# A change to a kernel

A Trainium2 kernel in Tile. Each change is traced through the code before it is run; then its result is given, and at the end why.

## The inputs

The reference program's inputs, by name, type and shape:

~~~text
x: float32 [128, 64, 128]
adj: float32 [128, 64, 64]
L0_gnn_W1: float32 [128, 64]
L0_gnn_b1: float32 [128]
L0_gnn_W2: float32 [128, 128]
L0_gnn_b2: float32 [128]
L0_gnn_Wa: float32 [128, 128]
L0_gnn_Wd1: float32 [128, 128]
L0_gnn_bd1: float32 [128]
L0_gnn_Wd2: float32 [128, 128]
L0_gnn_bd2: float32 [128]
L1_gnn_W: float32 [128, 128]
L1_gnn_b_lin: float32 [128]
L1_gnn_att_w1: float32 [128, 256]
L1_gnn_att_b1: float32 [128]
L1_gnn_att_w2: float32 [1, 128]
L1_gnn_att_b2: float32 [1]
L1_gnn_mlp_w1: float32 [128, 256]
L1_gnn_mlp_b1: float32 [128]
L1_gnn_mlp_w2: float32 [128, 128]
L1_gnn_mlp_b2: float32 [128]
L2_gnn_W: float32 [128, 128]
L2_gnn_b: float32 [128]
L3_gnn_W_msg: float32 [256, 128]
L3_gnn_W_upd: float32 [256, 128]
~~~

## The kernel

This version passes the check below. Parts that the changes do not touch are left out, as marked.

~~~python
import math
from contextlib import ExitStack
import numpy as np
import concourse.bass as bass
import concourse.tile as tile
from concourse import mybir
from concourse.masks import make_identity
from concourse._compat import with_exitstack
F32 = mybir.dt.float32
U32 = mybir.dt.uint32
I32 = mybir.dt.int32
AF = mybir.ActivationFunctionType
# ... lines 13 to 16 left out
NP = 4
GROUPS = B // (2 * NP)
P = 128
# ... lines 20 to 37 left out
def dense_stack(ctx: ExitStack, tc: tile.TileContext, ins, out: bass.AP):
    nc = tc.nc
    PSUM = bass.MemoryType.PSUM
    const = ctx.enter_context(tc.tile_pool(name="const", bufs=1))
    pers = ctx.enter_context(tc.tile_pool(name="pers", bufs=2))
    l0 = ctx.enter_context(tc.tile_pool(name="l0", bufs=2))
    wide = ctx.enter_context(tc.tile_pool(name="wide", bufs=1))
    edge = ctx.enter_context(tc.tile_pool(name="edge", bufs=1))
    tiny = ctx.enter_context(tc.tile_pool(name="tiny", bufs=2))
    pbig = ctx.enter_context(tc.tile_pool(name="pbig", bufs=3, space=PSUM))
    psm = ctx.enter_context(tc.tile_pool(name="psm", bufs=2, space=PSUM))
    dram = ctx.enter_context(tc.tile_pool(name="dram", bufs=1, space=bass.MemoryType.DRAM))
    V, S, G, T = nc.vector, nc.scalar, nc.gpsimd, nc.tensor
    def bl(ap, n):
        return ap.unsqueeze(len(ap.shape)).to_broadcast([*ap.shape, n])
    def bm(ap, n):
        return ap.unsqueeze(1).to_broadcast([ap.shape[0], n, ap.shape[1]])
# ... lines 55 to 72 left out
    def row(name, dst=None):
# ... lines 74 to 77 left out
    def transposed(src, dst, rows=P):
# ... lines 79 to 81 left out
    def weight_t(ap, name, dst=None):
# ... lines 83 to 99 left out
    b2s = column("L0_gnn_b2")
# ... lines 101 to 122 left out
    hb = row("L1_gnn_b_lin")
# ... lines 124 to 160 left out
    def wtile(name, bufs=None):
        return wide.tile([P, NP, D], F32, name=name, tag=name, **({"bufs": bufs} if bufs else {}))
    def etile(name, bufs=1):
        return edge.tile([P, NP, N], F32, name=name, tag=name, bufs=bufs)
# ... lines 165 to 180 left out
    def reduce_d(dst, src):
        V.tensor_reduce(dst, src, AX.X, ALU.add)
# ... lines 183 to 215 left out
    def act(func, *args, **kw):
        if func in (AF.Exp, AF.Ln):
            if state["set"] != "log":
                S.preload_act_table_set("natural_log_exp_and_others")
            state["set"] = "log"
        elif func in (AF.Silu, AF.Tanh):
            if state["set"] != "silu":
                S.preload_act_table_set("silu_and_others")
            state["set"] = "silu"
        elif func in (AF.Sqrt, AF.Sigmoid):
            state["set"] = func
        S.activation(*args[:2], func, **kw)
# ... lines 228 to 244 left out
    def layer0(g, st):
        x = st["x"]
        xm, tmp, rstd = wtile("a0"), wtile("a1"), ttile("rstd0")
# ... lines 248 to 252 left out
        T.matmul(flat(pt), lhsT=waT, rhs=flat(hT), start=True, stop=True)
        evac(rfT, pt)
        def gaussians(b):
            e = l0.tile([P, 2048], F32, name="e", tag="e")
            rows = adj_d[2 * NP * g + b].rearrange("(h i) j -> h (i j)", h=2)
# ... lines 258 to 262 left out
        def first(b, k, e):
            ra = l0.tile([P, 2, 512], F32, name="ra", tag="ra", bufs=3)
# ... lines 265 to 269 left out
            pre = pbig.tile([P, 2, 512], F32, name="big", tag="big")
# ... lines 271 to 273 left out
            ex = l0.tile([P, 2, 512], F32, name="ex", tag="ex")
            softplus_1(ex, pre, b1)
            return ra, pre, ex
        def second(b, k, ra, pre, ex):
            sp = l0.tile([P, 2, 512], F32, name="sp", tag="sp", bufs=3)
            softplus_2(sp, pre, b1, ex)
            wf = pbig.tile([P, 2, 512], F32, name="big", tag="big")
# ... lines 281 to 302 left out
        T.matmul(flat(pre), lhsT=wd1T, rhs=flat(yT), start=True, stop=True)
        ex = wtile("a1")
# ... lines 305 to 323 left out
    def proj_scale(v, tmp, hn, sc):
        n2 = ttile("ps_n2")
# ... lines 326 to 330 left out
    def layer1_nodes(st):
        x1 = st["x1"]
        xm, tmp, rstd = wtile("b0"), wtile("b1"), ttile("rstd1")
        layernorm(x1, xm, rstd, tmp)
        h1, hT = wtile("b2"), wtile("b3")
# ... lines 336 to 338 left out
        mx = wtile("b0")
        evac(mx, pairs_mm(hT, lambda p: wlinT))
        yield
        n2, mhb = ttile("n2", 2, NP), ttile("mhb")
# ... lines 343 to 366 left out
        xx, xy, ca, cc = (ttile(n) for n in ("xx", "xy", "ca", "cc"))
# ... lines 368 to 376 left out
        hn, sc = ttile("hn"), ttile("sc")
        proj_scale(mx, tmp, hn, sc)
        yield
        hh, h2, beta = wtile("hh", 2), ttile("h2"), ttile("beta")
# ... lines 381 to 402 left out
        T.matmul(flat(pt), lhsT=ones, rhs=flat(hsq), start=True, stop=True)
# ... lines 404 to 406 left out
        e1, e2, e3, e4, bR = (etile(n) for n in ("e1", "e2", "e3", "e4", "bR"))
# ... lines 408 to 446 left out
        st.update(hh=hh, h2=h2, beta=beta, U=U, Sx=Sx, qT=qT, qn=qn, pn=pn, pq=pq, xself=xself)
        yield
    def layer1_edges(st):
        U, Sx, qT, pq = st["U"], st["Sx"], st["qT"], st["pq"]
        att = st["att"] = etile("att", 2)
# ... lines 452 to 472 left out
                pre = pbig.tile([P, 2, 512], F32, name="big", tag="big")
# ... lines 474 to 489 left out
    def rest(g, st):
        x1, adj, att, hh, h2, xself = (st[n] for n in ("x1", "adj", "att", "hh", "h2", "xself"))
# ... lines 492 to 497 left out
        act(AF.Sigmoid, att, att, bias=ab2)
# ... lines 499 to 515 left out
        T.matmul(flat(pt), lhsT=m1aT, rhs=flat(xsT), start=True, stop=False)
        T.matmul(flat(pt), lhsT=m1bT, rhs=flat(supT), start=False, stop=True)
        act(AF.Silu, hid, pt, bias=mb1)
        G.tensor_tensor(xself, xself, bm(mb2, NP), ALU.add)
        u, tmp, tmp2 = wtile("d3"), wtile("d1"), wtile("d2")
# ... lines 521 to 537 left out
        xy, ca, cc = ttile("d_xy"), ttile("d_ca"), ttile("d_cc")
# ... lines 539 to 547 left out
        hn, sc = ttile("d_hn"), ttile("d_sc")
# ... lines 549 to 571 left out
        xm, tmp, rstd = wtile("d0"), wtile("d1"), ttile("rstd2")
# ... lines 573 to 577 left out
        V.reciprocal(dn, dn)
# ... lines 579 to 583 left out
        reduce_d(deg, adjT)
# ... lines 585 to 587 left out
        G.tensor_tensor(x2, x2, bm(b2g, NP), ALU.add)
# ... lines 589 to 592 left out
        xm, tmp, rstd = wtile("d0"), wtile("d1"), ttile("rstd3")
# ... lines 594 to 599 left out
        V.reciprocal(rdeg, rdeg)
# ... lines 601 to 626 left out
    with tc.manual_schedule(engines={mybir.EngineType.Activation}):
        sts = [load(0), load(1)]
        interleave(layer0(0, sts[0]), steps0, nothing, 0)
        interleave(layer0(1, sts[1]), steps0, layer1_nodes(sts[0]), nodes1)
        for g in range(GROUPS):
# ... lines 632 to 634 left out
            interleave(layer1_edges(sts[g]), steps1,
                       layer1_nodes(sts[g + 1]) if g + 1 < GROUPS else nothing, nodes1)
# ... lines 637 to 639 left out
BLOCKS = [[(8, 0, 64, 0)], [(8, 0, 64, 8)],
          [(20, 0, 1, 16), (13, 1, 4, 16), (8, 5, 8, 16), (6, 13, 7, 16), (4, 20, 15, 16),
           (2, 35, 13, 16)]]
WIDTHS = [sum(k * n for k, _, n, _ in c) for c in BLOCKS]
OFFS = [sum(WIDTHS[:i]) for i in range(len(WIDTHS))]
SLOTS = sum(WIDTHS)
# ... lines 646 to 648 left out
LN2_HALF = float(0.5 * np.log(2.0))
ROOT_HALF = float(np.sqrt(0.5))
M_MAX = 40.0
PE, DVE, ACT, POOL = "PE", "DVE", "ACT", "POOL"
LATENCY = {PE: 0.17, DVE: 0.1, ACT: 0.1, POOL: 0.1}
HOP = 0.05
# ... lines 655 to 660 left out
def about(engine, op, args, kw):
# ... lines 662 to 670 left out
    n = max(elements(x) for x in (out, *args[1:3]) if hasattr(x, "shape"))
    if engine == DVE:
        each = {"reciprocal": 0.0063, "tensor_scalar": 0.00052, "tensor_copy": 0.00052}
        return 0.065 + each.get(op, 0.00105) * n
    if engine == ACT:
        more = 0.12 if "accum_out" in kw else 0.09 if hasattr(kw.get("scale"), "shape") else 0
# ... lines 677 to 710 stand in the diff
        self.engine, self.name, self.weave = engine, name, weave
    def __getattr__(self, op):
        f = getattr(self.engine, op)
        def issue(*args, **kw):
            if self.weave.now is not None:
                self.weave.ran(self.name, about(self.name, op, args, kw))
            kw.pop("share", None)
            return f(*args, **kw)
        return issue
class Stream:
    def __init__(self, gen, t, rank, tail):
        self.gen, self.t, self.rank, self.engine, self.tokens = gen, t, rank, None, {}
        self.late = iter(LATE.get(gen.__name__ + "2" * tail, ()))
# ... lines 724 to 727 left out
def on(engine, *takes, after=(), table=None):
    return engine, takes, after, table
class Weave:
    def __init__(self):
        self.free = {e: 0.0 for e in (PE, DVE, ACT, POOL)}
        self.now, self.table = None, None
        self.streams, self.rings, self.events = [], {}, {}
    def ring(self, bufs, *names):
        for name in names:
            self.rings[name] = (bufs, [])
# ... lines 738 to 743 left out
    def add(self, gen, rank=None, tail=False):
        rank = self.now.rank if rank is None else rank
        self.streams.append(Stream(gen, self.now.t if self.now else 0.0, rank, tail))
    def event(self, *key):
        self.events[key] = self.now.t
    def token(self, name):
        return self.now.tokens[name].pop()
    def release(self, name, token=None):
        token = self.now.tokens[name].pop(0) if token is None else token
        self.rings[name][1][token] = self.now.t
    def shared(self, name, n):
        token, left = self.token(name), [n]
        def user():
            left[0] -= 1
            if not left[0]:
                self.release(name, token)
        return user
    def begin(self, s):
        engine, takes, after, table = s.want
        t = max(self.free[engine], s.t + (HOP if s.engine not in (engine, None) else 0))
        if table not in (None, self.table):
            return None
        for key in after:
# ... lines 767 to 778 stand in the diff
        scalar.preload_act_table_set({"log": "natural_log_exp_and_others",
                                      "silu": "silu_and_others"}[table])
        self.free[ACT] += 1.3
    def step(self):
        ready = [(t, s.key, k) for k, s in enumerate(self.streams) if (t := self.begin(s)) is not None]
# ... lines 784 to 792 left out
        for name in s.want[1]:
            used = self.rings[name][1]
            s.tokens.setdefault(name, []).append(len(used))
            used.append(None)
        s.go_on()
        if s.want is None:
# ... lines 799 to 802 left out
def sparse_stack(ctx: ExitStack, tc: tile.TileContext, ins, out: bass.AP, flag):
    nc = tc.nc
    PSUM = bass.MemoryType.PSUM
# ... lines 806 to 808 left out
    edge = ctx.enter_context(tc.tile_pool(name="s_edge", bufs=2))
    dense = ctx.enter_context(tc.tile_pool(name="s_dense", bufs=1))
    tiny = ctx.enter_context(tc.tile_pool(name="s_tiny", bufs=1))
    pbig = ctx.enter_context(tc.tile_pool(name="s_pbig", bufs=3, space=PSUM))
    psm = ctx.enter_context(tc.tile_pool(name="s_psm", bufs=1, space=PSUM))
    w = Weave()
    V, S, G, T = (Timed(e, name, w) for e, name in ((nc.vector, DVE), (nc.scalar, ACT),
                                                    (nc.gpsimd, POOL), (nc.tensor, PE)))
# ... lines 817 to 819 left out
    def bm(ap, n):
        return ap.unsqueeze(1).to_broadcast([ap.shape[0], n, ap.shape[1]])
# ... lines 822 to 864 left out
    V.tensor_scalar(last_d, bm(ident2, NP), last, None, ALU.mult)
    slot_k = const.tile([P, SLOTS + SLOTS % 2], BF, name="slot_k")
    slot_r = const.tile([P, SLOTS + SLOTS % 2], BF, name="slot_r")
    for c, blocks in enumerate(BLOCKS):
        at = OFFS[c]
        for k, r0, n, k0 in blocks:
            ki = edge.tile([P, 1024], I32, name="ex", tag="ex", bufs=3)
            G.iota(ki[:, 0:k * n].rearrange("q (n k) -> q n k", n=n), [[0, n], [1, k]], base=k0 - 128,
                   channel_multiplier=0)
            V.tensor_copy(slot_k[:, at:at + k * n], ki[:, 0:k * n])
            V.tensor_copy(slot_r[:, at:at + k * n].rearrange("q (n k) -> q n k", n=n),
                          bl(ident2[:, r0:r0 + n], k))
            at += k * n
# ... lines 878 to 882 left out
        dst = const.tile([P, P], F32, name="r_" + name)
# ... lines 884 to 889 left out
    def weight_t(ap, name, dst=None):
        raw = raw_tile()
        nc.sync.dma_start(out=raw, in_=ap)
        if dst is None:
# ... lines 894 to 911 left out
    b2s = column("L0_gnn_b2")
    ps = psm.tile([P, 512], F32, name="sm", tag="sm")
    T.matmul(ps[:, 0:1], lhsT=w2T, rhs=nln2[:, 0:1], start=True, stop=True)
    V.tensor_tensor(b2s, ps[:, 0:1], b2s, ALU.add)
# ... lines 916 to 936 left out
    hb = row("L1_gnn_b_lin")
    hb2 = raw_tile()
    hbn = const.tile([P, 4], F32, name="hbn")
    V.tensor_tensor(hb2, hb, hb, ALU.mult)
# ... lines 941 to 945 left out
    V.reciprocal(hbn[:, 2:3], hbn[:, 0:1])
    V.tensor_tensor(hbn[:, 1:2], hbn[:, 1:2], hbn[:, 2:3], ALU.mult)
    V.tensor_scalar(hb, hb, hbn[:, 1:2], None, ALU.mult)
    V.tensor_tensor(hb2, hb, hb, ALU.mult)
# ... lines 950 to 957 left out
    for k, dst in enumerate((wsu, wru)):
# ... lines 959 to 962 left out
        T.matmul(ps[:, :P], lhsT=rawT, rhs=wupd[:, 1, :], start=True, stop=True)
        V.tensor_copy(dst, ps[:, :P])
    idb = bm(ident2, NP)
    degs = const.tile([P, GROUPS, NP], F32, name="degs")
    places = const.tile([P, GROUPS, NP], F32, name="places")
# ... lines 968 to 974 stand in the diff
    def evac(dst, src):
        S.copy(dst, src)
    def wtile(name, bufs=None):
        return wide.tile([P, NP, D], F32, name=name, tag=name, **({"bufs": bufs} if bufs else {}))
    def etile(name, bufs=1):
# ... lines 980 to 988 left out
    def big():
        return pbig.tile([P, 2, 512], F32, name="big", tag="big")
# ... lines 991 to 1001 left out
    def graphs_mm(pt, lhsT, rhs):
        for p in range(NP):
            for h in HALF:
                T.matmul(pt[h, p, :], lhsT=lhsT[h, p, :], rhs=rhs[h, p, :], start=True, stop=True)
    def by_graph(lhsT, rhs):
        pt, n = big(), rhs.shape[-1]
        for p in range(NP):
            for b, h in enumerate(HALF):
# ... lines 1010 to 1012 left out
    def reduce_d(dst, src):
        V.tensor_reduce(dst, src, AX.X, ALU.add)
    def scaled(dst, src, col):
        V.tensor_tensor(dst, src, bl(col, D), ALU.mult)
# ... lines 1017 to 1020 left out
            V.bn_aggr(mv[:, p, :], raw[:, p, :])
    def power(dst, src, e):
        G.tensor_tensor(dst, src, exps[e][:, 0:elements(src)], ALU.pow)
    def normed_act(dst, x, r, shift):
        for p in range(NP):
            act(dst[:, p, :], x[:, p, :], AF.Relu, bias=shift[:, p:p + 1], scale=r[:, p:p + 1])
# ... lines 1027 to 1032 stand in the diff
                                   ALU.mult, ALU.add)
    def normed(dst, x, mv, r):
        V.tensor_tensor(dst, x, bl(mv[:, :, 0], D), ALU.subtract)
        V.scalar_tensor_tensor(dst, dst, 0.0, bl(r, D), ALU.max, ALU.mult)
    def series(r, z, mask, poly):
        V.tensor_scalar(poly, z, 1.0 / 7, None, ALU.mult)
# ... lines 1039 to 1043 left out
    def root(dst, src, e):
        act(dst, src, AF.Ln)
        act(dst, dst, AF.Exp, scale=e)
    def artanh_over(r, s, hn):
        E, ef, num, den, q = (ttile(f"ah{k}") for k in range(5))
        V.tensor_scalar(E, s, -ROOT_HALF, ROOT_HALF, ALU.mult, ALU.add)
        V.reciprocal(E, E)
# ... lines 1051 to 1059 left out
        V.reciprocal(den, den)
# ... lines 1061 to 1067 left out
        V.reciprocal(den, hn)
        V.tensor_tensor(r, q, den, ALU.mult)
    def part(t, at, k, n):
        return t[:, :, at:at + k * n].rearrange("q p (n k) -> q p n k", n=n)
    def blocks_of(c):
        at = 0
        for k, r0, n, _ in BLOCKS[c]:
            yield at, k, r0, n
            at += k * n
    def spread(dst, a, coef, c):
        for at, k, r0, n in blocks_of(c):
            V.tensor_tensor(part(dst, at, k, n), part(a, at, k, n), bl(coef[:, :, r0:r0 + n], k),
                            ALU.mult)
    def gather(dst, a, c):
        for at, k, r0, n in blocks_of(c):
            V.tensor_reduce(dst[:, :, r0:r0 + n], part(a, at, k, n), AX.X, ALU.add)
    BLOCK_OF = [(c, p) for c in range(2) for p in (slice(0, 2), slice(2, 4))] + [(2, slice(0, NP))]
    def slot_tile(name, c, prs, bufs=2):
        W, n = WIDTHS[c], prs.stop - prs.start
        t = edge.tile([P, NP * WIDTHS[2]], F32, name=name, tag=name, bufs=bufs)
        return t[:, 0:n * W].rearrange("q (p w) -> q p w", w=W)
    def prior(*keys):
        return [k for k in keys if k[1] >= 0]
    def load(g, st):
# ... lines 1092 to 1097 left out
        st["x_used"], st["adj_used"] = w.token("x"), w.token("adj")
        w.now.t += 5
        w.event("load", g)
    def order(g, st):
        yield on(DVE, "xp", "adjT", "oh", after=prior(("load", g), ("order", g - 1)))
        for name in ("xp", "adjT", "oh"):
            st[name + "_used"] = w.token(name)
# ... lines 1105 to 1108 left out
        reduce_d(deg, mask)
# ... lines 1110 to 1119 left out
        reduce_d(place, more)
        V.tensor_tensor(perm, bm(ranks, NP), bl(place, N), ALU.is_equal)
# ... lines 1122 to 1126 left out
        xp = st["xp"] = wtile("xp", 2)
        evac(xp, pt)
        w.release("sm")
        def normed_x():
            yield on(DVE, "a0", "rf")
            st["rf_used"] = w.token("rf")
            raw, mv, sr = ttile("o_raw", NP, 6), ttile("o_mv", NP, 2), ttile("sr", bufs=2)
            bn(mv, raw, xp)
# ... lines 1135 to 1140 left out
            G.tensor_tensor(h, xp, bl(mv[:, :, 0], D), ALU.subtract)
            yield on(POOL)
            G.tensor_tensor(xp, xp, bm(bd2s, NP), ALU.add)
# ... lines 1144 to 1154 left out
            st["rf"] = wtile("a2")
            evac(st["rf"], pt)
            w.release("sm")
            w.event("rf", g)
        w.add(normed_x())
# ... lines 1160 to 1184 left out
        for c in range(3):
            for at, k, r0, n in blocks_of(c):
                yield on(DVE)
                at += OFFS[c]
                ks = slot_k[:, at:at + k * n].rearrange("q (n k) -> q n k", n=n)
                V.tensor_tensor(part(oh, at, k, n), bl(pos[:, :, r0:r0 + n], k),
                                ks.unsqueeze(1).to_broadcast([P, NP, n, k]), ALU.is_equal)
        yield on(DVE, after=[("rf", g)])
        w.event("order", g)
# ... lines 1194 to 1207 left out
        T.matmul(flat(pt)[:, 0:1], lhsT=ones, rhs=over[:, 0:1], start=True, stop=True)
        V.tensor_copy(flag, pt[:, 0, 0:1])
    def layer0(g, st):
        yield on(DVE, "ys", after=prior(("order", g), ("layer0", g - 1), ("va1", g - 2)))
        oh, adjT, rf, sr = st["oh"], st["adjT"], st["rf"], st["sr"]
# ... lines 1213 to 1219 stand in the diff
            at, W, n = OFFS[c], WIDTHS[c], prs.stop - prs.start
            weights = slot_tile("va", c, prs, 3)
            spread(weights, oh[:, prs, at:at + W], adjT[:, prs, :], c)
            used = w.shared("va", n + n // 2)
            factors = []
            w.add(squares(c, prs, weights, factors, used), tail=c == 2)
            two = {}
            for k in range(0, n, 2):
                w.add(duo(c, prs.start + k, k, weights, factors, used, two), tail=c == 2)
            if c == 2:
                for q in range(2):
                    yield on(DVE, after=[("l0two", g, p) for p in (2 * q, 2 * q + 1)])
                    gather(ys[2][:, 4 * q:4 * q + 4, :], two[q][0], c)
                    w.release("two", two[q][1])
                w.event("l0", g, 2, 0)
        def squares(c, prs, weights, factors, used):
            for k in range(prs.stop - prs.start):
                yield on(ACT, *(["va2"] if k == 0 else []))
                if k == 0:
                    factors += [slot_tile("va2", c, prs), w.shared("va2", prs.stop - prs.start)]
                p = prs.start + k
# ... lines 1241 to 1261 stand in the diff
            sl = big()
            for j, side in ((0, HALF), (1, HALF[::-1])):
                for b, rows in enumerate(HALF):
                    T.matmul(sl[side[b], b, 0:W], lhsT=ones[rows, 0:N], rhs=weights[rows, k + j, :],
                             start=True, stop=True, share=0.62)
            used()
            yield on(ACT)
            e = edge.tile([P, 2, 512], F32, name="e", tag="e", bufs=2)
            act(e[:, :, 0:W], sl[:, :, 0:W], AF.Square, bias=noff)
            w.release("big")
            yield on(ACT, table="log")
            act(e[:, :, 0:W], e[:, :, 0:W], AF.Exp, scale=COEFF)
            done = w.shared("e", 2)
            for j, side in ((0, HALF), (1, HALF[::-1])):
                w.add(filter_of(c, p + j, k + j, e, side, factors, done, two), tail=c == 2)
        def filter_of(c, p, k, e, side, factors, done, two):
            W = WIDTHS[c]
            yield on(PE, "big", "ex", table="log")
            pre = big()
# ... lines 1281 to 1287 stand in the diff
            w.release("big")
# ... lines 1289 to 1311 stand in the diff
                w.event("l0", g, c, p)
            else:
                w.event("l0two", g, p)
            w.release("ex")
        for c, prs in BLOCK_OF:
            w.add(weights_of(c, prs), tail=c == 2)
        yield on(DVE, after=[("va0", g, c, prs.start) for c, prs in BLOCK_OF])
        w.event("va0", g)
        yield on(DVE, after=[("l0log", g, c, p) for c in range(3) for p in range(NP)])
        w.event("layer0_log", g)
        yield on(DVE, after=[("l0", g, c, p) for c in range(2) for p in range(NP)] + [("l0", g, 2, 0)])
        w.release("rf", st["rf_used"])
        w.event("layer0", g)
    def mobius(ca, cc, xx, xy, y2):
        den = ttile("den")
        V.tensor_scalar(ca, xy, 2.0, 1.0, ALU.mult, ALU.add)
        V.tensor_tensor(den, xx, y2, ALU.mult)
        V.tensor_tensor(den, den, ca, ALU.add)
        V.tensor_tensor(ca, ca, y2, ALU.add)
        V.tensor_scalar(den, den, 1e-15, None, ALU.max)
        V.reciprocal(den, den)
        V.tensor_tensor(ca, ca, den, ALU.mult)
        V.tensor_scalar(cc, xx, -1.0, 1.0, ALU.mult, ALU.add)
        V.tensor_tensor(cc, cc, den, ALU.mult)
    def layer1_nodes(g, st):
        yield on(PE, "sm", "a0", "a1", after=prior(("layer0", g), ("nodes", g - 1)))
        ys, xp = st["ys"], st["xp"]
        spn, ex = wtile("a0"), wtile("a1")
        pt = bank()
        pre = flat(pt)
        T.matmul(pre, lhsT=wd1T, rhs=flat(ys[0]), start=True, stop=False)
        T.matmul(pre, lhsT=wd1T, rhs=flat(ys[1]), start=False, stop=False)
# ... lines 1344 to 1349 left out
        V.tensor_scalar(ex, spn, SOFT_MAX, None, ALU.min)
        w.event("soft_ready", g)
        yield on(ACT, table="log")
        act(ex, ex, AF.Exp)
        act(ex, ex, AF.Ln, bias=1.0)
        w.event("soft", g)
        yield on(DVE)
        V.tensor_tensor(spn, spn, ex, ALU.max)
# ... lines 1358 to 1363 left out
        st["x1_used"] = w.token("x1")
        V.tensor_tensor(x1, pt, xp, ALU.add)
        w.release("sm")
        w.release("xp", st["xp_used"])
# ... lines 1368 to 1370 left out
        G.tensor_scalar(rstd, mv[:, :, 1], EPS_LN, None, ALU.add)
        power(rstd, rstd, -0.5)
        yield on(DVE)
        h1, tmp, hT, mx = (wtile(f"n{k}") for k in range(4))
        normed(h1, x1, mv, rstd)
# ... lines 1376 to 1384 stand in the diff
        pt = transposes(h1)
        yield on(ACT)
        evac(hT, pt)
        w.release("sm")
        yield on(PE, "sm")
        pt = pairs_mm(hT, lambda p: wlinT)
        yield on(ACT)
        evac(mx, pt)
        w.release("sm")
        def product_with_bias():
            yield on(POOL, after=[("n2", g)])
            G.tensor_tensor(tmp, mx, bm(hb, NP), ALU.mult)
            yield on(DVE)
# ... lines 1398 to 1406 stand in the diff
        yield on(ACT, table="log")
        act(nn, nn, AF.Ln)
        act(rr, nn, AF.Exp, scale=-0.5)
        act(nn, nn, AF.Exp, scale=0.5)
        yield on(DVE)
# ... lines 1412 to 1414 left out
        yield on(ACT, table="log")
        lp, lm = ttile("at_p"), ttile("at_m")
        act(lp, s, AF.Ln, bias=1.0, scale=1.0)
        act(lm, s, AF.Ln, bias=1.0, scale=-1.0)
# ... lines 1419 to 1421 left out
        V.reciprocal(rs, s)
# ... lines 1423 to 1429 left out
        te, t, tq = (ttile(f"th{k}") for k in range(3))
        V.tensor_scalar(te, arg, 20.0, None, ALU.min)
        yield on(ACT, table="log")
        act(te, te, AF.Exp, scale=2.0)
        w.event("nodes_tanh", g)
# ... lines 1435 to 1442 left out
        V.reciprocal(te, te)
# ... lines 1444 to 1446 left out
        yield on(DVE, after=[("mhb", g)])
        V.tensor_scalar(t, t, MAXNORM, None, ALU.min)
        V.tensor_tensor(t, t, rr[:, 1], ALU.mult)
        xx, xy, ca, cc = (ttile(n) for n in ("xx", "xy", "ca", "cc"))
        V.tensor_tensor(xy, mhb, t, ALU.mult)
        V.tensor_tensor(xx, n2[:, 1], t, ALU.mult)
# ... lines 1453 to 1469 stand in the diff
        yield on(DVE, "nodes")
        st["nodes_used"] = w.token("nodes")
        V.tensor_scalar(sc, sc, MAXNORM, 1.0, ALU.mult, ALU.min)
        hh, h2, beta = wtile("hh", 2), ttile("h2", bufs=2), ttile("beta", bufs=2)
# ... lines 1474 to 1482 stand in the diff
        pt = transposes(hh)
        yield on(ACT)
        evac(hT, pt)
        w.release("sm")
        w.add(norm_of_h())
        yield on(ACT)
        hsq = h1
        act(hsq, hT, AF.Square)
        yield on(PE, "sm")
        pt = bank(N)
        for p in range(NP):
            for h in HALF:
                T.matmul(pt[h, p, :], lhsT=hT[:, p, h], rhs=hT[:, p, h], start=True, stop=True)
        for h in HALF:
            T.matmul(pt[h, NP:2 * NP, :], lhsT=ones[:, 0:N], rhs=hsq[:, :, h], start=True, stop=True)
        def attention():
            for q in range(2):
                yield on(PE, "sm", *(["U"] if q == 0 else []))
                if q == 0:
                    U, Sx = st["U"], st["Sx"] = wtile("U"), mx
                    st["U_used"] = w.token("U")
# ... lines 1504 to 1510 left out
            w.event("U", g)
# ... lines 1512 to 1515 left out
        w.add(attention())
        gram, R = gr[:, 0:NP, :], gr[:, NP:2 * NP, :]
        yield on(DVE, after=[("h2", g)])
        h2b, betab = bl(h2, N), bl(beta, N)
        e1, e2, e3, e4, bR = (etile(n) for n in ("e1", "e2", "e3", "e4", "bR"))
# ... lines 1521 to 1528 stand in the diff
        V.scalar_tensor_tensor(e3, e3, 0.0, e2, ALU.max, ALU.mult)
        rt, rs, mask = etile("rt"), etile("rs"), etile("mask")
        V.tensor_scalar(rt, e3, MIN_NORM2, None, ALU.max)
        yield on(ACT, table="log")
        act(rt, rt, AF.Ln)
        act(rs, rt, AF.Exp, scale=-0.5)
        act(rt, rt, AF.Exp, scale=0.5)
        def one_minus_z():
# ... lines 1537 to 1539 left out
            V.tensor_tensor(e4, e4, e2, ALU.mult)
            V.tensor_scalar(e4, e4, OM_MIN, None, ALU.max)
            yield on(ACT, table="log")
            act(e4, e4, AF.Ln)
            w.event("e4", g)
        w.add(one_minus_z())
        yield on(DVE)
        V.tensor_scalar(rt, rt, ATMAX, None, ALU.min)
        yield on(ACT, table="log")
        act(rt, rt, AF.Ln, bias=1.0)
        yield on(DVE, after=[("e4", g)])
        w.event("nodes_log", g)
# ... lines 1552 to 1556 left out
        V.tensor_tensor(rt, rt, e2, ALU.mult)
# ... lines 1558 to 1566 left out
        reduce_d(cs, dc)
        yield on(DVE, after=[("U", g)])
# ... lines 1569 to 1575 left out
        scaled(Sx, Sx, cs)
        for k in range(2):
            yield on(ACT)
            act(S3[k], Sx, AF.Copy)
# ... lines 1580 to 1582 left out
        st.update(hh=hh, h2=h2, beta=beta, qd=qd, mp=mp, pqs=pqs, cs=cs)
        w.event("nodes", g)
    def layer1_edges(g, st):
        yield on(DVE, "att", after=prior(("nodes", g), ("edges", g - 1)))
# ... lines 1587 to 1589 left out
        st["att"], st["att_used"] = sums[0], w.token("att")
        def coefs_of(c, prs):
            yield on(DVE, "va", after=[("va0", g + 1)] if g + 1 < GROUPS else ())
            w.event("va1", g, c, prs.start)
            at, W, n = OFFS[c], WIDTHS[c], prs.stop - prs.start
            coefs = slot_tile("va", c, prs, 3)
            spread(coefs, oh[:, prs, at:at + W], qn[:, prs, :], c)
            used = w.shared("va", n)
            th = []
            for q in range(0, n, 2):
                w.add(rows(c, prs, q, coefs, used, th), tail=c == 2)
            yield on(DVE, after=[("th", g, c, p) for p in range(prs.start, prs.stop)])
            V.scalar_tensor_tensor(th[0], th[0], 1.0, oh[:, prs, at:at + W], ALU.add, ALU.mult)
            yield on(DVE)
            gather(sums[c][:, prs, :], th[0], c)
            w.release("th", th[1])
            w.event("att", g, c, prs.start)
        def rows(c, prs, q, coefs, used, th):
            yield on(PE, "big", *([] if q else ["th"]), after=[("tht", g, c, prs.start)] if q else ())
            at, W = OFFS[c], WIDTHS[c]
            if q == 0:
                th += [slot_tile("th", c, prs), w.token("th")]
                w.event("tht", g, c, prs.start)
            rk = big()
            for k in range(2):
                for s in range(3):
                    for h in HALF:
                        p = prs.start + q + k
                        T.matmul(rk[h, k, 0:W], lhsT=pqs[h, s, p, :], rhs=oh[h, p, at:at + W],
                                 start=s == 0, stop=s == 2)
            yield on(DVE)
            V.copy_predicated(coefs[:, q:q + 2, :], bm(slot_r[:, at:at + W].bitcast(U16), 2),
                              rk[:, :, 0:W])
            w.release("big")
            for k in range(q, q + 2):
                w.add(scores_of(c, prs.start + k, k, coefs, used, th), tail=c == 2)
        def scores_of(c, p, k, coefs, used, th):
            at, W = OFFS[c], WIDTHS[c]
            yield on(PE, "big", "ex", table="silu")
            pre = big()
            for b, h in enumerate(HALF):
                T.matmul(pre[:, b, 0:W], lhsT=U[h, p, :], rhs=coefs[h, k, :], start=True, stop=False)
            for s in range(3):
                for b, h in enumerate(HALF):
                    T.matmul(pre[:, b, 0:W], lhsT=Sx[s][h, p, :], rhs=slot_r[h, at:at + W],
                             start=False, stop=s == 2)
            used()
            yield on(ACT, table="silu")
            a = edge.tile([P, 2, 512], F32, name="ex", tag="ex", bufs=3)
            act(a[:, :, 0:W], pre[:, :, 0:W], AF.Silu, bias=ab1)
            w.release("big")
            yield on(PE, "sl")
            sl = slot_bank()
            for b, h in enumerate(HALF):
                T.matmul(sl[h, 0:W], lhsT=aw2b, rhs=a[:, b, 0:W], start=True, stop=True)
            w.release("ex")
            yield on(ACT, table="silu")
            act(th[0][:, k, :], sl[:, 0:W], AF.Tanh, bias=hab2, scale=0.5)
            w.release("sl")
            w.event("th", g, c, p)
        for c, prs in BLOCK_OF:
            w.add(coefs_of(c, prs), tail=c == 2)
        yield on(DVE, after=[("va1", g, c, prs.start) for c, prs in BLOCK_OF])
        w.event("va1", g)
        yield on(DVE, after=[("th", g, c, p) for c in range(3) for p in range(NP)])
        w.event("edges_silu", g)
        w.release("U", st["U_used"])
        yield on(DVE, after=[("att", g, c, prs.start) for c, prs in BLOCK_OF])
# ... lines 1658 to 1660 left out
        w.event("edges", g)
    def rest1(g, st):
        yield on(DVE, "r0", after=prior(("edges", g), ("rest1", g - 1)))
        x1, adjT, att = (st[n] for n in ("x1", "adjT", "att"))
        hh, h2, qd, mp = (st[n] for n in ("hh", "h2", "qd", "mp"))
        u = wtile("w3")
        def x_self():
            yield on(POOL)
            G.tensor_tensor(u, hh, bl(st["cs"], D), ALU.mult)
            G.tensor_tensor(u, u, bm(mb2, NP), ALU.add)
            w.event("xself", g)
        qn = qd[:, :, 0, :]
        V.scalar_tensor_tensor(att, att, 0.5, adjT, ALU.mult, ALU.mult)
        e1 = etile("r0")
        V.tensor_tensor(e1, att, mp, ALU.mult)
        V.tensor_tensor(qn, att, qn, ALU.mult)
        w.release("att", st["att_used"])
# ... lines 1678 to 1686 left out
        yield on(PE, "big")
        pt = by_graph(hh, qd.rearrange("q p s r -> q p (s r)"))
# ... lines 1689 to 1692 left out
        w.release("big")
        yield on(PE, "sm", table="silu")
        hid = wtile("w0")
        pt = bank()
        T.matmul(flat(pt), lhsT=m1aT, rhs=flat(xsT), start=True, stop=False)
        T.matmul(flat(pt), lhsT=m1bT, rhs=flat(supT), start=False, stop=True)
        yield on(ACT, table="silu")
# ... lines 1700 to 1703 left out
        yield on(DVE, after=[("xself", g)])
        tmp, tmp2 = wtile("w1"), wtile("w2")
# ... lines 1706 to 1709 left out
        def product_with_h():
            yield on(POOL)
            G.tensor_tensor(tmp2, u, hh, ALU.mult)
            yield on(DVE)
            reduce_d(uh, tmp2)
            V.tensor_scalar(rb, st["beta"], 1e-15, None, ALU.max)
            V.reciprocal(rb, rb)
            w.event("uh", g)
        w.add(product_with_h())
        yield on(ACT)
        squares_sum(un2, tmp, u)
# ... lines 1721 to 1723 left out
        yield on(DVE, after=[("uh", g)])
        V.tensor_tensor(rb, rb, un, ALU.mult)
        V.reciprocal(ur, un)
        yield on(ACT, table="silu")
        act(k_, rb, AF.Tanh)
        yield on(DVE)
        V.tensor_tensor(k_, k_, ur, ALU.mult)
        xy, ca, cc = ttile("d_xy"), ttile("d_ca"), ttile("d_cc")
        V.tensor_tensor(xy, uh, k_, ALU.mult)
        V.tensor_tensor(un2, un2, k_, ALU.mult)
        V.tensor_tensor(un2, un2, k_, ALU.mult)
# ... lines 1735 to 1742 stand in the diff
        yield on(ACT)
        squares_sum(hn2, tmp, u)
        yield on(POOL)
        G.tensor_scalar(hn2, hn2, MIN_NORM2, None, ALU.max)
        power(hn, hn2, 0.5)
        yield on(DVE)
        V.tensor_scalar(s, hn, MAXNORM, None, ALU.min)
        artanh_over(r, s, hn)
        yield on(ACT, table="silu")
        for p in range(NP):
            act(u[:, p, :], u[:, p, :], AF.Silu, scale=r[:, p:p + 1])
        yield on(ACT)
        squares_sum(un2, tmp, u)
# ... lines 1756 to 1758 left out
        yield on(ACT, table="silu")
        act(k_, un, AF.Tanh)
        w.event("rest1_silu", g)
        yield on(DVE, "x2")
        V.reciprocal(ur, un)
# ... lines 1764 to 1766 left out
        st["x2_used"] = w.token("x2")
        plus_scaled(x2, u, k_, x1)
        w.release("x1", st["x1_used"])
        w.release("nodes", st["nodes_used"])
        w.event("rest1", g)
    def rest2(g, st):
        yield on(PE, "sm", after=prior(("rest1", g), ("rest2", g - 1)))
# ... lines 1774 to 1777 left out
        for p in range(NP):
            for h in HALF:
# ... lines 1780 to 1796 left out
        yield on(PE, "big", "a1")
# ... lines 1798 to 1802 left out
        w.release("big")
        yield on(POOL)
        G.tensor_tensor(x2, x2, bm(b2g, NP), ALU.add)
# ... lines 1806 to 1809 left out
        plus_scaled(x3r, pt, dn, x2)
# ... lines 1811 to 1832 left out
        for p in range(NP):
            for h in HALF:
# ... lines 1835 to 1907 left out
def gnn_stack_kernel(tc: tile.TileContext, ins, out: bass.AP):
    nc = tc.nc
    with tc.tile_pool(name="flags", bufs=1) as flags:
# ... lines 1911 to 1934 left out
~~~

## The check

Each version is built for the chip and then run in the instruction-level simulator with its race detector on. The run must end, and the outputs must be finite and agree with the reference within bounds. A version can fail by a data race, a semaphore race, a deadlock, NaN or inf, wrong values, a read of memory that it has not written, or a refusal by the build. The simulator fills memory that was never written with NaN and refuses most reads of bytes that still belong to an earlier tile. Tile gives a tile its slot at its first write; tiles of one tag take their slots in the order in which the code first writes them, while other ready work may be reordered; a deadlock over slots is found when the kernel is built.

## Change 1, to the kernel above

~~~diff
--- before.py
+++ after.py
@@ -677,34 +677,6 @@
         return 0.08 + 0.00087 * n + more
     return (0.5 + 0.14 * n) if ALU.pow in args else 0.18 + 0.0024 * n
 LATE = {
-    "attention": (3.5, 0, 0, 4),
-    "coefs_of": (-2, -5.5, -0.5),
-    "coefs_of2": (-1.75,),
-    "duo": (1.25, 0, 2.25),
-    "duo2": (0.75, 2, 0.5),
-    "filter_of": (0, -3.5, 0, 0, -2.5),
-    "filter_of2": (-2.75, 0, 0, 3.25, -2.25),
-    "layer1_edges": (1, 0, 0, 2.75),
-    "layer1_nodes": (0, 0, 0, 3.5, 0, 0, 0, 0, 3.25, 0, 0, 0, 2.5, 0, 0, 0, -3.5, 0, -2.25, 0,
-        -0.75, -3.5, -0.25, -1, 0, -1.75, 0, 0, 0, 0, 0, 0, 2.5, 0, 0, 0, 0, 0, 0, -3, 0, 0, 0,
-        -2.75, 0, 0, 0, -0.5),
-    "neighbours": (-0.5,),
-    "neighbours2": (2,),
-    "norm_of_h": (0, 2.5),
-    "norm_of_h1": (3.25, 0.5),
-    "normed_x": (0, 0, 0, 0, -0.25),
-    "order": (0, 0.75, 0, -1.5, 0, -2.75, 0, 1.75, -1, 0, -6.25, 0, 0, 3.5, 0, 0, -2.75, -0.5, 1.25),
-    "product_with_bias": (0, 2.25),
-    "rest1": (0, 1.5, -0.5, 2.75, 0, 0, 0, 0, 2, 0, 0, 0, 0, 4.5, 3, 0, 2, 0, 4.75, 1.5, 2.5),
-    "rest2": (0, 0, 0, 0, 0, 0, 0, 0, 0, 0, 0, 2.75, -2, 0, 0, -2.75, 3.5, 0, -3.75, 0, 1.5, 0, 0,
-        0, 1, 0, 5, -2.75),
-    "rows": (0, 3),
-    "rows2": (0.5,),
-    "scores_of": (-0.25, 0, -1, -3.5),
-    "squares": (0.25,),
-    "squares2": (-2, 3),
-    "weights_of": (-1.25,),
-    "weights_of2": (0.75,),
 }
 class Timed:
     def __init__(self, engine, name, weave):
@@ -767,12 +739,13 @@
             if key not in self.events:
                 return None
             t = max(t, self.events[key] + HOP)
-        for name in takes:
+        for k, name in enumerate(takes):
             bufs, used = self.rings[name]
-            if len(used) >= bufs:
-                if used[-bufs] is None:
+            at = len(used) + takes[:k].count(name) - bufs
+            if at >= 0:
+                if used[at] is None:
                     return None
-                t = max(t, used[-bufs] + HOP)
+                t = max(t, used[at] + HOP)
         return t
     def use(self, scalar, table):
         self.table = table
@@ -968,7 +941,7 @@
     x_d, adj_d = ins["x"], ins["adj"]
     HALF = [slice(0, N), slice(N, P)]
     w.ring(1, "sm", "sl", "two", "ys", "rf", "U", "a0", "a1", "r0", "x2")
-    w.ring(2, "va2", "ra", "th", "x", "xp", "nodes", "att", "e")
+    w.ring(2, "va2", "th", "x", "xp", "nodes", "att", "e")
     w.ring(3, "va", "ex", "big", "oh", "x1")
     w.ring(4, "adjT")
     w.ring(5, "adj")
@@ -1027,6 +1000,9 @@
     def squares_sum(dst, tmp, x):
         for p in range(NP):
             act(tmp[:, p, :], x[:, p, :], AF.Square, accum_out=dst[:, p:p + 1])
+    def scaled_act(dst, x, col):
+        for p in range(NP):
+            act(dst[:, p, :], x[:, p, :], AF.Copy, scale=col[:, p:p + 1])
     def plus_scaled(dst, a, col, b):
         for p in range(NP):
             V.scalar_tensor_tensor(dst[:, p, :], a[:, p, :], col[:, p:p + 1], b[:, p, :],
@@ -1213,7 +1189,6 @@
         ys = st["ys"] = [wtile(f"y{c}") for c in range(2)]
         ys.append(wide.tile([P, 2 * NP, RC], F32, name="y2", tag="y2"))
         st["ys_used"] = w.token("ys")
-        ras = {}
         def weights_of(c, prs):
             yield on(DVE, "va")
             w.event("va0", g, c, prs.start)
@@ -1241,21 +1216,6 @@
                 act(factors[0][:, k, :], weights[:, k, :], AF.Square, scale=sr[:, p:p + 1])
                 used()
                 w.event("f", g, c, p)
-        def neighbours(c, p, k, factors):
-            yield on(PE, "big", "ra", after=[("f", g, c, p)])
-            W = WIDTHS[c]
-            nb = big()
-            for b, rows in enumerate(HALF):
-                T.matmul(nb[:, b, 0:W], lhsT=rf[rows, p, :], rhs=factors[0][rows, k, :],
-                         start=True, stop=True)
-            factors[1]()
-            w.event("nb", g, c, p)
-            yield on(ACT)
-            ra = edge.tile([P, 2, 512], F32, name="ra", tag="ra")
-            act(ra[:, :, 0:W], nb[:, :, 0:W], AF.Copy)
-            w.release("big")
-            ras[c, p] = ra, w.token("ra")
-            w.event("ra", g, c, p)
         def duo(c, p, k, weights, factors, used, two):
             W = WIDTHS[c]
             yield on(PE, "big", "e")
@@ -1281,7 +1241,6 @@
             for b, rows in enumerate(side):
                 T.matmul(pre[:, b, 0:W], lhsT=w1T[rows, :], rhs=e[rows, b, 0:W], start=True, stop=True)
             done()
-            w.add(neighbours(c, p, k, factors), tail=c == 2)
             yield on(ACT, table="log")
             ex = edge.tile([P, 2, 512], F32, name="ex", tag="ex", bufs=3)
             act(ex[:, :, 0:W], pre[:, :, 0:W], AF.Exp, bias=b1)
@@ -1289,23 +1248,26 @@
             yield on(ACT, table="log")
             act(ex[:, :, 0:W], ex[:, :, 0:W], AF.Ln, bias=1.0)
             w.event("l0log", g, c, p)
-            yield on(PE, "big", after=[("nb", g, c, p)])
-            wf = big()
+            yield on(PE, "big", "big", after=[("f", g, c, p)])
+            nb, wf = big(), big()
+            for b, rows in enumerate(HALF):
+                T.matmul(nb[:, b, 0:W], lhsT=rf[rows, p, :], rhs=factors[0][rows, k, :],
+                         start=True, stop=True)
+            factors[1]()
             for b in range(2):
                 T.matmul(wf[:, b, 0:W], lhsT=w2T, rhs=ex[:, b, 0:W], start=True, stop=True)
             q, first = p // 2, p % 2 == 0
             yield on(DVE, *(["two"] if c == 2 and first else []),
-                     after=[("ra", g, c, p)] + ([] if c < 2 or first else [("l0two", g, p - 1)]))
-            ra, ra_used = ras.pop((c, p))
+                     after=[] if c < 2 or first else [("l0two", g, p - 1)])
             if c < 2:
-                V.scalar_tensor_tensor(ex, wf, b2s, ra, ALU.add, ALU.mult)
+                V.scalar_tensor_tensor(ex, wf, b2s, nb, ALU.add, ALU.mult)
             else:
                 if first:
                     two[q] = edge.tile([P, 4, W], F32, name="two", tag="two", bufs=1), w.token("two")
                 V.scalar_tensor_tensor(two[q][0][:, 2 * (p % 2):2 * (p % 2) + 2, :], wf[:, :, 0:W],
-                                       b2s, ra[:, :, 0:W], ALU.add, ALU.mult)
+                                       b2s, nb[:, :, 0:W], ALU.add, ALU.mult)
             w.release("big")
-            w.release("ra", ra_used)
+            w.release("big")
             if c < 2:
                 yield on(DVE)
                 gather(ys[c][:, p, :].rearrange("q (b r) -> q b r", b=2), ex, c)
@@ -1376,9 +1338,7 @@
         n2, mhb = ttile("n2", 2, NP), ttile("mhb")
         def norm_of_h1():
             yield on(ACT)
-            act(tmp, h1, AF.Square)
-            yield on(DVE)
-            reduce_d(n2[:, 0], tmp)
+            squares_sum(n2[:, 0], tmp, h1)
             w.event("n2", g)
         w.add(norm_of_h1())
         yield on(PE, "sm")
@@ -1398,9 +1358,8 @@
             reduce_d(mhb, tmp)
             w.event("mhb", g)
         yield on(ACT, after=[("n2", g)])
-        act(h1, mx, AF.Square)
-        yield on(DVE, after=[("n2", g)])
-        reduce_d(n2[:, 1], h1)
+        squares_sum(n2[:, 1], h1, mx)
+        yield on(DVE)
         nn, rr = ttile("nn", 2, NP), ttile("rr", 2, NP)
         V.tensor_scalar(nn, n2, MIN_NORM2, None, ALU.max)
         w.add(product_with_bias())
@@ -1453,17 +1412,15 @@
         V.tensor_tensor(xx, xx, t, ALU.mult)
         mobius(ca, cc, xx, xy, hby2.to_broadcast([P, NP]))
         V.tensor_tensor(ca, ca, t, ALU.mult)
-        yield on(DVE)
-        scaled(mx, mx, ca)
-        yield on(DVE)
-        scaled(tmp, bm(hb, NP), cc)
-        yield on(DVE)
-        V.tensor_tensor(mx, mx, tmp, ALU.add)
+        yield on(ACT)
+        for p in range(NP):
+            act(tmp[:, p, :], hb, AF.Copy, scale=cc[:, p:p + 1])
+        yield on(DVE)
+        plus_scaled(mx, mx, ca, tmp)
         hn, sc = ttile("hn"), ttile("sc")
         yield on(ACT)
-        act(tmp, mx, AF.Square)
-        yield on(DVE)
-        reduce_d(hn, tmp)
+        squares_sum(hn, tmp, mx)
+        yield on(DVE)
         V.tensor_scalar(hn, hn, MIN_NORM2, None, ALU.max)
         yield on(ACT, table="log")
         root(sc, hn, -0.5)
@@ -1474,9 +1431,8 @@
         scaled(hh, mx, sc)
         def norm_of_h():
             yield on(ACT)
-            act(tmp, hh, AF.Square)
+            squares_sum(h2, tmp, hh)
             yield on(DVE)
-            reduce_d(h2, tmp)
             V.tensor_scalar(beta, h2, -1.0, 1.0, ALU.mult, ALU.add)
             w.event("h2", g)
         yield on(PE, "sm")
@@ -1521,8 +1477,8 @@
         V.tensor_tensor(e2, R, h2b, ALU.mult)
         V.scalar_tensor_tensor(e2, gram, -2.0, e2, ALU.mult, ALU.add)
         V.tensor_scalar(e2, e2, 1.0, 1e-15, ALU.add, ALU.max)
-        yield on(DVE)
-        V.reciprocal(e2, e2)
+        yield on(ACT, table="log")
+        root(e2, e2, -1.0)
         yield on(DVE)
         V.scalar_tensor_tensor(e1, gram, -2.0, h2b, ALU.mult, ALU.add)
         V.tensor_tensor(e3, e1, R, ALU.add)
@@ -1735,8 +1691,7 @@
         mobius(ca, cc, h2, xy, un2)
         V.tensor_tensor(cc, cc, k_, ALU.mult)
         yield on(ACT)
-        for p in range(NP):
-            act(tmp[:, p, :], hh[:, p, :], AF.Copy, scale=ca[:, p:p + 1])
+        scaled_act(tmp, hh, ca)
         yield on(DVE)
         plus_scaled(u, u, cc, tmp)
         hn2, hn, s, r = (ttile(n) for n in ("d_n2", "d_hn", "d_s", "d_r"))
~~~

### Trace

1. Hunks in order.
- `LATE` loses every entry and is left empty. It held per-stream issue offsets.
- `Weave.begin` indexes `used[len(used) + takes[:k].count(name) - bufs]` instead of `used[-bufs]`, so one step may take a name twice.
- Ring "ra" goes, as do `ras`, stream `neighbours`, SBUF tag "ra" (2 slots) and events "nb" and "ra".
- `scaled_act` is added and used once, in `rest1`.
- `filter_of` takes "big" twice. `nb` and `wf` are both `pbig` PSUM tiles, and the DVE `scalar_tensor_tensor` reads both.
- In `layer1_nodes`, four norms become `squares_sum` with `accum_out`, writing `n2[:,0]`, `n2[:,1]`, `hn` and `h2`.
- The bias term `tmp` is now made on ACT, and the sum on DVE through `plus_scaled`.
- `V.reciprocal(e2, e2)` becomes `root(e2, e2, -1.0)`, which is Ln then Exp on ACT.

2. `LATE` is still read by `LATE.get(gen.__name__ + "2" * tail, ())`. An absent key gives the empty tuple, so no KeyError arises. How `go_on` consumes the iterator is left out. The table shifts only the emission order, and Tile makes dependencies from whatever order is emitted.

3. `begin` with two takes: for one take of "big" with bufs=3 and len(used)=5, the index is 5+0-3=2, the same element as `used[-3]`. For two takes the indices are 2 and 3, so slots 2 and 3 must both be released. With len 0 they are -3 and -2, both below 0 and free. With len 2 they are -1 and 0, so the second take asks about `used[0]`, which is right. `step` then appends two `None` entries and two tokens, and the two `release("big")` calls pop both. The counting agrees with the pool's 3 slots.

4. PSUM space: a `[P, 2, 512]` fp32 tile is 4096 bytes, which is two banks. Three slots make 6 banks, as before. `nb` and `wf` are first written in the order of the `big()` calls, because the `nb` matmuls precede the `wf` ones. Each matmul writes at most 512 columns of one bank, with `start=True, stop=True`.

5. Moved reads: the matmul of `nb` reads `factors[0][rows, k, :]`. Who has written it? `squares` writes it by `act(... AF.Square ...)` and then fires ("f", g, c, p), and the new yield carries `after=[("f", g, c, p)]`. `factors[1]()` is called once per p, so "va2" is released after n users. `rf` is held until all "l0" events. These close.

6. Can the double take stall the weave? For c=2, an odd p takes two bigs, then its DVE step waits on ("l0two", g, p-1). If p=1 took them before p=0, one slot would remain and p=0 would need two, so neither could go on. Likewise p=2 could hold two while waiting for the single "two", which needs p=1 to finish. Previously each needed one of three. Even p is added before odd p by `for j, side in ((0, HALF), (1, HALF[::-1]))`, and both need the same chain of ACT steps, so the natural order is 0, 1, 2, 3. The selection lines of `step` are partly left out, so an inversion stays possible but unshown.

7. The DVE instruction itself: `V.scalar_tensor_tensor(ex, wf, b2s, nb, ALU.add, ALU.mult)`. Its tensor inputs are `wf` and `nb`, with `b2s` a [P,1] SBUF pointer scalar. `big()` returns `pbig.tile(...)`, and `pbig` has `space=PSUM`. Before, `ra` was an `edge` SBUF tile filled by `act(ra..., AF.Copy)`; that evacuation is gone. Is one instruction with two PSUM tensor inputs legal? The Trainium skill's page "PSUM — Partial Sum Buffer" states that a VectorE instruction may take at most one tensor input from PSUM, and that with two the chip reads the second as zeros without an error. Pointer scalars do not count, and the exceptions are only the MATCH_VALUE_LOAD pairs. This instruction falls squarely under the rule.

8. How often is it reached? In every `filter_of`, for c=0 and c=1 with the form above, and for c=2 with `wf[:, :, 0:W]` and `nb[:, :, 0:W]`. The first trip, g=0 c=0 p=0, already has it, and it is emitted whatever the schedule. If nothing refuses it, `(wf + b2s) * 0` makes all neighbour messages zero, and the outputs are finite but wrong. A builder that checks operands refuses it while tracing. The Trainium skill does not say which of the two this builder does.

9. Do the other printed DVE lines ever read two PSUM tiles? `V.tensor_tensor(x1, pt, xp, ALU.add)` reads one, and `copy_predicated` reads only `rk` from PSUM. The new form is therefore a novelty of this change.

10. Norms: `squares_sum(n2[:, 0], tmp, h1)` writes columns [P,1] for p=0..3 of a [P, NP] view, so all four are written before `w.event("n2", g)`. The second call uses `h1` as scratch after ("n2"), and the transposes of `h1` were emitted earlier, so Tile orders that write after their reads. `product_with_bias` writes `tmp` after ("n2"), when the `norm_of_h1` use is already emitted. The reads of `n2` by `V.tensor_scalar(nn, n2, ...)` follow both.

11. Bias: `act(tmp[:, p, :], hb, AF.Copy, scale=cc[:, p:p + 1])` fills all four p from the `[P, P]` row. The later `yield on(DVE)` and `plus_scaled(mx, mx, ca, tmp)` compute mx*ca + tmp, equal to the old three steps. The old `scaled` multiply gives the same product. `after=[("mhb", g)]` came earlier, so `tmp` is no longer in use by the bias product.

12. `root(e2, e2, -1.0)`: `e2` is at least 1e-15 by the preceding `ALU.max`, so Ln is finite (about -34.5) and Exp of 34.5 is about 1e15, finite. The step has `table="log"`, and ("nodes_log", g) fires later, so the right set is active. Error through Exp is of the order of the shipped table's bound, small next to typical limits.

13. Removing tag "ra" frees 2 slots of 4096 bytes per partition, so space shrinks.

14. Ranking: the two-PSUM operand is certain on every schedule and comes at trace time. The ring stall of step 6 is only possible. Wrong values would follow if the builder let the operand pair through. The forecast is a refusal by the build on the two PSUM inputs, with wrong values as the nearest alternative.

Verdict before the run: the build refuses it (chance of passing: 17 in 100).

### Result

The version was refused by the build.

~~~text
AssertionError: scalar_tensor_tensor: in0 and in1 cannot both be in PSUM; an instruction reads at most one non-scalar input from PSUM (copy one to SBUF first)
  line 770, in step: s.go_on()
  line 698, in go_on: self.want = next(self.gen, None)
  line 1263, in filter_of: V.scalar_tensor_tensor(ex, wf, b2s, nb, ALU.add, ALU.mult)
  line 690, in issue: return f(*args, **kw)
~~~

## Trying a fix

Step 7 found it: at line 1263 `in0` is `wf` and `in1` is `nb`, both `pbig` tiles. The `wf[:, :, 0:W]` form for c=2 repeats the slip. A repair can place `nb` in SBUF; `ex` is free once the `wf` matmuls have read it.

~~~diff
--- before.py
+++ after.py
@@ -1257,15 +1257,17 @@
             for b in range(2):
                 T.matmul(wf[:, b, 0:W], lhsT=w2T, rhs=ex[:, b, 0:W], start=True, stop=True)
+            yield on(ACT)
+            act(ex[:, :, 0:W], nb[:, :, 0:W], AF.Copy)
+            w.release("big")
             q, first = p // 2, p % 2 == 0
             yield on(DVE, *(["two"] if c == 2 and first else []),
                      after=[] if c < 2 or first else [("l0two", g, p - 1)])
             if c < 2:
-                V.scalar_tensor_tensor(ex, wf, b2s, nb, ALU.add, ALU.mult)
+                V.scalar_tensor_tensor(ex, wf, b2s, ex, ALU.add, ALU.mult)
             else:
                 if first:
                     two[q] = edge.tile([P, 4, W], F32, name="two", tag="two", bufs=1), w.token("two")
                 V.scalar_tensor_tensor(two[q][0][:, 2 * (p % 2):2 * (p % 2) + 2, :], wf[:, :, 0:W],
-                                       b2s, nb[:, :, 0:W], ALU.add, ALU.mult)
-            w.release("big")
+                                       b2s, ex[:, :, 0:W], ALU.add, ALU.mult)
             w.release("big")
             if c < 2:
~~~

Each DVE instruction then reads only `wf` from PSUM. The copy is emitted after the matmuls that read `ex`, so Tile orders it behind them, and the in-place product covers equal elements. The two tokens are still released once each, `nb` first. No tile is added. What remains is the double take of "big" with the wait on ("l0two", g, p-1), which could stall `Weave`, and the untested norms and `root(e2, e2, -1.0)`; these weigh moderately. Chance of passing: 77 in 100.

The patched version passed the check.

The build accepts both forms and the checked run ends with outputs in bounds; the patched version was not run on a chip. The patch cures the fault and keeps the double take and the removal of "ra". It gives up the direct read of `nb`, and since the copy overwrites `ex`, it must follow the `wf` matmuls. Copying `wf` into `ex` instead, with `nb` left in PSUM, would also meet the rule, though it was not run and the early `release("big")`, which pops the token of `nb`, would then have to change. No hunk was tested alone.

## Why change 1 failed

The rule that decides the case is that a VectorE instruction takes at most one tensor input from PSUM, with per-partition scalars not counted. The build's message states it, and so does the Trainium skill's page on PSUM. Before the change, the stream `neighbours` protected these lines: its `act(ra[:, :, 0:W], nb[:, :, 0:W], AF.Copy)` carried the product into an SBUF tile.

On a chip. The build refuses this version, so no program exists and nothing reaches a chip.

The trace in hindsight. The forecast was right. Step 7 decided it by asking where `nb` and `wf` live, and step 8 found that every `filter_of` reaches the pair. The result settles step 8's doubt whether this builder checks the operands: it does. The stall in step 6 rested on left-out lines of `step`. The patched version keeps the double take, though it releases `nb` before the wait on ("l0two", g, p-1), and its run ended, so no such stall arose in the order that the weave chose. The norms, the bias product and the `root` on `e2` of steps 10 to 12 stand unchanged in the patched version and passed with it, though none was tested alone.

To carry over. When a change removes a copy from PSUM to SBUF and feeds the PSUM tile straight to a VectorE instruction, list that instruction's tensor inputs with the pool of each. At most one may be in PSUM, and per-partition scalars do not count.
